# A change to a kernel

A Trainium2 kernel in raw Bass. Each change is traced through the code before it is run; then its result is given, and at the end why.

## The inputs

From the reference program:

~~~python
kernel_name = 'mk_flamingo_gated_d2_seqx_r4_8abd23'
~~~

The reference program's inputs, by name, type and shape:

~~~text
x: float32 [4, 1024, 256]
ctx_1024: float32 [4, 77, 256]
mask_BxS2_bk0: bool [4, 77]
g_xattn: float32 [2]
g_ffn: float32 [2]
L0_xattn_Wq: float32 [256, 256]
L0_xattn_bq: float32 [256]
L0_xattn_Wk: float32 [256, 256]
L0_xattn_bk: float32 [256]
L0_xattn_Wv: float32 [256, 256]
L0_xattn_bv: float32 [256]
L0_xattn_Wo: float32 [256, 256]
L0_xattn_bo: float32 [256]
L0_ffn_router_weight: float32 [8, 256]
L0_ffn_gate_up_proj: float32 [8, 256, 256]
L0_ffn_down_proj: float32 [8, 256, 128]
L0_ffn_shared_gate_w: float32 [512, 256]
L0_ffn_shared_up_w: float32 [512, 256]
L0_ffn_shared_down_w: float32 [256, 512]
L0_ffn_shared_expert_gate_w: float32 [1, 256]
L1_xattn_W_Q: float32 [256, 1024]
L1_xattn_W_K: float32 [256, 1024]
L1_xattn_W_V: float32 [256, 1024]
L1_xattn_W_O: float32 [1024, 256]
L1_ffn_gate_w: float32 [32, 256]
L1_ffn_w_gate_up: float32 [32, 256, 256]
L1_ffn_w_down: float32 [32, 128, 256]
L1_ffn_shared_w_gate_up: float32 [256, 256]
L1_ffn_shared_w_down: float32 [128, 256]
~~~

## The kernel

This version passes the check below. Parts that the changes do not touch are left out, as marked.

~~~python
from contextlib import ExitStack
import numpy as np
import concourse.bass as bass
from concourse import mybir
ALU = mybir.AluOpType
ACT = mybir.ActivationFunctionType
AX = mybir.AxisListType
F32 = mybir.dt.float32
BF16 = mybir.dt.bfloat16
I32 = mybir.dt.int32
F32R = mybir.dt.float32r
P = 128
B, L, D = 4, 1024, 256
S = 77
T = B * L
TILES = T // P
CHUNK = 512
CT = CHUNK // P
CHUNKS = T // CHUNK
KD = D // P
# ... lines 21 to 27 left out
BLOCKS = T * K0 // (2 * P) + E0 - 1
# ... lines 29 to 31 left out
HS = H1 * S
EPS = 1e-5
E1, K1, CAP = 32, 4, 256
SLOTS = E1 * CAP
ROW = 292
ROW0 = 260
# ... lines 38 to 44 stand in the diff
        return
    eng.wait_ge(sem, value)
def wait_apart(eng, sem, value, passed):
    if isinstance(value, int):
        want(eng, sem, value)
# ... lines 50 to 52 left out
class Chain:
# ... lines 54 to 63 left out
    def mark(self, ins):
        ins.then_inc(self.sem, 1)
        if self.i is None:
# ... lines 67 to 74 left out
def build(nc, io):
    root = ExitStack()
    with root:
# ... lines 78 to 107 left out
        ln_xn, ln_T, ln_xT = sem("ln_xn"), sem("ln_T"), sem("ln_xT")
        mt_ones, mt_in = sem("mt_ones"), [sem("mt_in0"), sem("mt_in1")]
        ap_mm, ap_out = sem("ap_mm"), sem("ap_out")
        QB = CHUNKS
        st_d = nc.dram_tensor("st_d", (B, S, 2 * L), F32, kind="Internal").ap()
# ... lines 113 to 120 stand in the diff
        acc_d = nc.dram_tensor("acc_d", (T + 2 * P, D), F32, kind="Internal").ap()
        out = io["out"]
        x_v = io["x"].rearrange("(n p) d -> p n d", p=P)
        out_stored = sem("out_stored")
        out_v = out[0:T, :].rearrange("(n p) d -> p n d", p=P)
# ... lines 126 to 138 left out
        def ln_norm_job(dve, q, c, par):
# ... lines 140 to 142 left out
            for t in range(CT):
                dve.tensor_scalar(xn[:, par, t, :], x[:, bass.ds(tile0 + t, 1), :], mv[:, par, t, 0:1],
                                  rstd[:, par, t:t + 1], ALU.subtract, ALU.mult).then_inc(ln_xn, 1)
# ... lines 146 to 162 left out
        def normalise_job(dve, c):
# ... lines 164 to 167 left out
            for t in range(CT):
                src = x[:, c * CT + t, :].rearrange("p (a n) -> p a n", a=1).broadcast_to([P, K0, D])
                dve.tensor_scalar(rows[:, t, :, 0:D], src, mv[:, c % 2, t, 0:1], rstd[:, c % 2, t:t + 1],
                                  ALU.subtract, ALU.mult).then_inc(ln_xn, 1)
# ... lines 172 to 186 left out
        def ln_evict_job(act, q, par):
            act.wait_ge(ln_T, q + 1)
            for k in range(KD):
                act.activation(xnT[:, par, k, :], bank[:, k, :], ACT.Copy).then_inc(ln_xT, 1)
        one = ExitStack()
        with one:
# ... lines 193 to 236 left out
            skew_in, uv_mm, uv_out = [sem("skew_in0"), sem("skew_in1")], sem("uv_mm"), sem("uv_out")
# ... lines 238 to 247 left out
            FOLD = ((6, 7), (2, 3))
            with nc.Block() as block:
                @block.sync
                def _(sp):
                    def load_x(c):
                        sp.dma_start(x[:, c * CT:(c + 1) * CT, :], x_v[:, c * CT:(c + 1) * CT, :]).then_inc(x_in[c], 16)
                    def load_heads(m):
                        want(sp, f1_mm, 8 * (m - NH + 1))
                        cols = slice(m * P, (m + 1) * P)
                        for w, src in ((wk1, "wk1"), (wv1, "wv1")):
                            sp.dma_start(w[:, m % NH, :, :], io[src].rearrange("(k p) n -> p k n", p=P)[:, :, cols])\
                               .then_inc(w1_in[m % NH], 16)
                        for w, src in ((wqT1, "wqT1"), (wo1, "wo1")):
                            sp.dma_start(w[:, m % NH, :], io[src][cols, :]).then_inc(w1_in[m % NH], 16)
                    def store_heads(m):
# ... lines 263 to 265 left out
                        for b in range(B):
                            sp.dma_start(wqk_d[b].rearrange("(k p) n -> p k n", p=P)[:, :, 2 * m * S:2 * (m + 1) * S],
                                          wqk1[:, m % 2, :, b, :]).then_inc(qk1_stored[m % 2], 16)
                        sp.wait_ge(f1_out, 8 * m + 8)
                        for hh in range(2):
                            h = 2 * m + hh
                            sp.dma_start(vwo_d[:, h * S:(h + 1) * S, :].rearrange("b s n -> s b n"),
# ... lines 273 to 297 left out
                    for c in range(CHUNKS):
                        b, half = c // 2, c % 2
                        sp.wait_ge(s_out, c + 1)
                        for copy in range(2):
                            sp.dma_start(st_d[b, :, copy * L + half * CHUNK:copy * L + (half + 1) * CHUNK],
                                         sT[:, half, :]).then_inc(s_stored[half], 16)
                        if half:
                            for par in range(2):
                                sp.wait_ge(s_stored[par], 32 * (b + 1))
                            want(sp, uv_mm, b - 1)
# ... lines 308 to 325 left out
                def _(pool):
# ... lines 327 to 334 left out
                    def last_column(m):
                        pool.wait_ge(w1_in[m % NH], 64 * (m // NH + 1))
                        pool.tensor_scalar(wqT1[:, m % NH, 0:D - 1], wqT1[:, m % NH, 0:D - 1], wqT1[:, m % NH, D - 1:D], None,
                                           ALU.subtract).then_inc(wq_ready, 1)
# ... lines 339 to 349 left out
                def _(act):
# ... lines 351 to 367 left out
                    def keys_values(m):
                        act.wait_ge(kv1_mm, 2 * m + 1)
                        want(act, f1_mm, 8 * (m - 1))
                        act.activation(kT1[:, m % 2, :], bank[:, 4, 0:BS], ACT.Copy, scale=-DK ** -0.5).then_inc(k1_out, 1)
                        act.wait_ge(kv1_mm, 2 * m + 2)
                        act.activation(vT1[:, m % 2, :], bank[:, 5, 0:BS], ACT.Copy).then_inc(v1_out, 1)
                    def fold_heads(m):
                        want(act, qk1_stored[m % 2], 16 * B * (m // 2))
                        want(act, vo1_stored[m % 2], 16 * 2 * (m // 2))
                        for n in range(8):
                            i, hh = n // 2 % 2, n % 2
                            act.wait_ge(f1_mm, 8 * m + n + 1)
                            if n < 4:
                                act.activation(wqk1[0:P - i, m % 2, i, :, hh * S:(hh + 1) * S],
                                               bank[0:P - i, FOLD[i][hh], 0:BS].rearrange("p (b s) -> p b s", b=B), ACT.Copy)\
                                   .then_inc(f1_out, 1)
                            else:
                                act.activation(vwo1[:, m % 2, hh, 2 * i:2 * i + 2, :],
                                               bank[0:S, FOLD[i][hh], :].rearrange("p (b n) -> p b n", b=2), ACT.Copy,
# ... lines 387 to 406 left out
                def _(dve):
# ... lines 408 to 433 left out
                    dve.wait_ge(uv_mm, B)
                    uv = bank[:, 3, 0:B * 16].rearrange("p (b c u) -> p c b u", b=B, u=2)
                    dve.tensor_copy(sumU[:], uv[:, :, :, 0]).then_inc(uv_out, 1)
                    dve.tensor_copy(difV[:], uv[:, :, :, 1]).then_inc(uv_out, 1)
# ... lines 438 to 445 left out
                    step(dve.scalar_tensor_tensor(mean[:, CHUNK + 1:L], even[:, CHUNK + 1:L], c4,
                                                  odd[:, CHUNK - 1:0:-1], ALU.mult, ALU.subtract))
# ... lines 448 to 463 left out
                def _(pe):
# ... lines 465 to 513 left out
                    def fold_heads(m):
# ... lines 515 to 517 left out
                        heads = (slice(0, DK), slice(DK, 2 * DK))
# ... lines 519 to 525 left out
                        for i in range(B // 2):
                            want(pe, f1_out, 8 * m + 2 * i + 2)
                            for b in range(2):
                                at = slice((2 * i + b) * S, (2 * i + b + 1) * S)
                                for hh, rows in enumerate(heads):
                                    half = pe.matmul(bank[0:S, FOLD[i][hh], b * D:(b + 1) * D], vT1[rows, m % 2, at],
                                                     wo1[rows, m % NH, :], start=True, stop=True)
                                    if b == 1:
                                        half.then_inc(f1_mm, 1)
                    def delay_sums(b):
# ... lines 536 to 541 left out
                        last.then_inc(uv_mm, 1)
                    def correlation():
                        pe.wait_ge(uv_out, 2)
# ... lines 545 to 578 left out
        scores0 = sb("first_scores", [P, 2 * KD * HS], F32R, at=between, side="right")
        wqk_in = sem("wqk_in")
        def load_scores(sp, b, to):
            for low, src in enumerate((wqk_hi_d, wqk_lo_d)):
                sp.dma_start(to[:, low * KD * HS:(low + 1) * KD * HS].bitcast(F32).rearrange("p (k n) -> p k n", k=KD),
                             src[b].rearrange("(k p) n -> p k n", p=P)).then_inc(wqk_in, 16)
        two = ExitStack()
        with two:
# ... lines 587 to 589 left out
            shared_hi, shared_lo = (scores0[:, low * KD * SU * 2 * P:(low + 1) * KD * SU * 2 * P]
                                    .rearrange("p (k n) -> p k n", k=KD) for low in range(2))
# ... lines 592 to 627 left out
            blk = sb("block_numbers", [1, BLOCKS], at=two)
# ... lines 629 to 633 left out
            reach = sb("reached", [1, BLOCKS, E0], at=two)
            reached = sb("reached_start", [1, BLOCKS, E0], at=two)
            owner = sb("owner", [1, BLOCKS], at=two)
            begin = sb("begin", [1, BLOCKS], at=two)
            rowf = sb("row_f", [1, BLOCKS], at=two)
            ownf = sb("owner_f", [1, BLOCKS], at=two)
            idle = sb("idle_block", [1, BLOCKS], at=two)
            clrf = sb("clear_f", [1, E0], at=two)
            rowtab = sb("row_table", [1, BLOCKS], I32, at=two)
            owntab = sb("owner_table", [1, BLOCKS], I32, at=two)
# ... lines 644 to 650 left out
            part_in, PIN = skew_in, 64
            part_out, POUT = s_stored, 128
            part_hi_ready, PHI = uv_mm, B
            part_lo_ready, PLO = uv_out, 2
# ... lines 655 to 675 left out
            in_e, EIN = [qk1_stored[1], vo1_stored[1]], [256, 128]
            scattered = [*moved, *y0_in]
            U0 = SU * CHUNKS
            XT, XHI, LNT = 2 * (QB + CHUNKS), 2 * CHUNKS, QB + CHUNKS
            moved_to = [16 * CT * K0 * len(range(i, CHUNKS, 3)) for i in range(3)]
# ... lines 681 to 690 stand in the diff
                return rows0[:, 2 * (s % NX):2 * (s % NX) + 2, :]
            def y_rows(s, b):
                return x_rows(s)[:, b, 0:D]
            def of_block(buf, s):
                at = s // 2 % 2 * 2 * P
                return buf[:, s % 2, :, at:at + 2 * P]
            def dmas(q):
                return q // 2 + 1 + q % 2 * ((q + 1) // 6)
            def staged(q, low):
                low_at, high_at = ((wgu0[:, 0, :], wgu0[:, 1, :]), (wd0[:].rearrange("p u n -> p (u n)"), part_hi[:]))[q % 2]
                return low_at if low else high_at
            def width(q):
                return (2 * CHUNK, 2 * CHUNK, KD * (HS - 2 * CHUNK), 2 * CHUNK, 2 * CHUNK, CHUNK)[q % 6]
            def parts(q, wqk, vwo, at):
                b, j = q // 6, q % 6
                if j < 3:
                    w = width(q) // KD
                    cols = slice(j * CHUNK, j * CHUNK + w)
                    return [(wqk[b].rearrange("(k p) n -> p k n", p=P)[:, :, cols],
                             at[:, 0:KD * w].rearrange("p (k n) -> p k n", k=KD))]
                if j < 5:
                    rows = slice((j - 3) * CHUNK, (j - 2) * CHUNK)
                    return [(vwo[b, rows, :].rearrange("(j p) n -> p j n", p=P), at.rearrange("p (j n) -> p j n", n=D))]
                rest = HS - 2 * CHUNK - P
                return [(vwo[b, 2 * CHUNK:2 * CHUNK + P, :], at[:, 0:D]), (vwo[b, HS - rest:HS, :], at[0:rest, D:2 * D])]
            def pair(s):
                return s // 2 % 6
            with nc.Block() as block:
                @block.sync
                def _(sp):
                    def load_part(q):
                        if q < 2:
                            sp.wait_ge(w_lo_ready, 2)
                            sp.wait_ge(wd_lo_ready, 1)
                        else:
                            sp.wait_ge(part_out[q % 2], POUT + 32 * dmas(q - 2))
                        for src, dst in parts(q, wqk_d, vwo_d, staged(q, True)):
                            sp.dma_start(dst, src).then_inc(part_in[q % 2], 16)
# ... lines 729 to 748 left out
                    sp.wait_ge(z_done, 1)
                    clear_rows0(slice(PAD0, PAD0 + 2 * P))
                    for c in range(CHUNKS):
                        if c + 2 < CHUNKS:
                            sp.wait_ge(ap_mm, c + 1)
# ... lines 754 to 760 stand in the diff
                            sp.wait_ge(w_hi_ready, 3 + c + 1)
                            sp.wait_ge(w_lo_ready, 2 + c + 1)
                            expert_weights(c + 2)
                    sp.wait_ge(table_ready, TABLE + 1)
                    for e in range(E0):
                        first = sp.value_load(clrtab[0:1, e:e + 1], min_val=0, max_val=PAD0 - 2 * P)
                        clear_rows0(bass.ds(first, 2 * P))
                    sp.wait_ge(table_ready, TABLE + 2)
# ... lines 769 to 779 stand in the diff
                        sp.dma_start(x_rows(s), slots0_d[bass.ds(row, 2 * P), :].rearrange("(b p) w -> p b w", p=P))\
                          .then_inc(in_x[s % NX], 16)
                        if s == BLOCKS // 2 + 2:
                            clear(CHUNKS - 1)
                        if s == FIRST_SCORES:
                            sp.wait_ge(down_mm, U0)
                            load_scores(sp, 0, scores0)
                    for par in range(2):
                        sp.wait_ge(part_out[par], POUT + 32 * dmas(PIECES - 2 + par))
                    sp.wait_ge(cleared, 16 * (2 * CHUNKS + 1 + E0))
                @block.gpsimd
                def _(pool):
# ... lines 792 to 811 left out
                    pool.iota(blk[:], pattern=[[1, BLOCKS]], base=0, channel_multiplier=0,
                              allow_small_or_imprecise_dtypes=True).then_inc(consts0, 1)
                    pool.wait_ge(w_hi_ready, 3)
                    pool.tensor_tensor(wd_lo[:, E0 * D:], wd0[:].rearrange("p u n -> p (u n)"), wd_hi[:, E0 * D:].bitcast(F32),
                                       ALU.subtract).then_inc(wd_lo_ready, 1)
                    def low_part(c, u):
# ... lines 818 to 820 left out
                        pool.tensor_tensor(act_lo[:, u % 2, :], prod0[:, u % 2, :], act_hi[:, u % 2, :].bitcast(F32),
                                           ALU.subtract).then_inc(lo_ready, 1)
# ... lines 823 to 859 left out
                    for s in range(BLOCKS):
# ... lines 861 to 870 left out
                def _(act):
                    def evict(c):
                        act.wait_ge(ln_T, c + QB + 1)
                        want(act, up_mm, SU * (c - 1))
                        for k in range(KD):
                            act.activation(x_hi[:, c % 2, k, :], bank[:, k, :], ACT.Copy).then_inc(x_hi_ready, 1)
                    act.activation(wr_hi[:], wr0[:], ACT.Copy).then_inc(w_hi_ready, 1)
                    evict(0)
                    act.activation(shared_hi, wgu0[:], ACT.Copy).then_inc(w_hi_ready, 1)
                    act.activation(wd_hi[:, E0 * D:], wd0[:].rearrange("p u n -> p (u n)"), ACT.Copy).then_inc(w_hi_ready, 1)
# ... lines 881 to 889 left out
                    def high(c, u):
# ... lines 891 to 893 left out
                        act.activation(act_hi[:, u % 2, :], prod0[:, u % 2, :], ACT.Copy).then_inc(hi_ready, 1)
                    def split(e):
                        act.wait_ge(in_e[e % 2], EIN[e % 2] + 32 * (e // 2 + 1))
                        act.activation(wgu_hi[:, :, unit_cols(e)], wgu_e[:, e % 2, :, :], ACT.Copy)
                        act.activation(wd_hi[:, e * D:(e + 1) * D], wd_e[:, e % 2, :], ACT.Copy).then_inc(w_hi_ready, 1)
                    def part_high(q):
                        act.wait_ge(part_in[q % 2], PIN + 16 * dmas(q))
                        act.activation(staged(q, False)[:, 0:width(q)].bitcast(F32R), staged(q, True)[:, 0:width(q)], ACT.Copy)\
                           .then_inc(part_hi_ready, 1)
                    def store_part(q):
                        act.wait_ge(part_lo_ready, PLO + q + 1)
                        for low, wqk, vwo in ((False, wqk_hi_d, vwo_hi_d), (True, wqk_lo_d, vwo_lo_d)):
                            for dst, src in parts(q, wqk, vwo, staged(q, low)):
                                act.dma_start(dst, src).then_inc(part_out[q % 2], 16)
# ... lines 908 to 919 left out
                    high(0, 0)
                    normalise(1)
                    gated(0, 1)
                    high(0, 1)
                    for c in range(CHUNKS - 1):
# ... lines 925 to 928 left out
                        if c >= 1:
                            part_high(2 * c - 1)
                        gated(c, 3)
                        high(c, 2)
                        high(c, 3)
                        if c >= 1:
                            store_part(2 * c - 2)
                            store_part(2 * c - 1)
# ... lines 937 to 941 left out
                        if n < CHUNKS - 1:
                            tanh(n)
                        high(n, 0)
                        if n < CHUNKS - 1:
                            part_high(2 * c)
# ... lines 947 to 961 stand in the diff
                        act.activation(of_block(x_hi, s), bank[:, s % 2, :].rearrange("p (k t) -> p k t", k=KD), ACT.Copy)\
                           .then_inc(x_hi_ready, 1)
                    def block_silu(s):
                        act.wait_ge(gate_mm, U0 + s + 1)
                        act.wait_ge(prod_ready, U0 + s - 1)
# ... lines 967 to 969 left out
                    def block_hidden(s):
                        act.wait_ge(hT_mm, HT + s + 1)
                        act.wait_ge(down_mm, U0 + s - 1)
                        act.activation(act_hi[:, s % 2, 0:2 * P], bank[:, 6 + s % 2, 0:2 * P], ACT.Copy).then_inc(hi_ready, 1)
                    def block_out(s):
                        act.wait_ge(down_mm, U0 + s + 1)
                        act.activation(y_rows(s, 0), bank[:, 2 + s % 2, 0:D], ACT.Copy, scale=x_rows(s)[:, 0, D + 1:D + 2])\
# ... lines 977 to 979 left out
                    for s in range(BLOCKS + 2):
                        if s + 2 < BLOCKS:
                            block_rows(s + 2)
                        if s < BLOCKS:
                            block_silu(s)
                        if 1 <= s <= BLOCKS:
# ... lines 986 to 995 stand in the diff
                    def low_rows(c):
                        dve.wait_ge(x_hi_ready, 2 * c + 2)
                        want(dve, up_mm, SU * (c - 1))
                        for k in range(KD):
                            dve.tensor_tensor(x_lo[:, c % 2, k, :], bank[:, k, :], x_hi[:, c % 2, k, :].bitcast(F32),
                                              ALU.subtract).then_inc(ln_xT, 1)
# ... lines 1002 to 1005 left out
                    def route(c):
# ... lines 1007 to 1029 left out
                        dve.tensor_tensor(z[:, par, 0, :], v8[:, par, :, 0], v8[:, par, :, 1], ALU.subtract)
# ... lines 1031 to 1072 left out
                    def low_part(c, u):
# ... lines 1074 to 1077 left out
                        dve.tensor_tensor(act_lo[:, u % 2, :], prod0[:, u % 2, :], act_hi[:, u % 2, :].bitcast(F32),
                                          ALU.subtract).then_inc(lo_ready, 1)
# ... lines 1080 to 1087 left out
                    def split(e):
                        dve.wait_ge(w_hi_ready, 3 + e + 1)
                        dve.tensor_tensor(wgu_lo[:, :, unit_cols(e)], wgu_e[:, e % 2, :, :],
                                          wgu_hi[:, :, unit_cols(e)].bitcast(F32), ALU.subtract)
                        dve.tensor_tensor(wd_lo[:, e * D:(e + 1) * D], wd_e[:, e % 2, :],
                                          wd_hi[:, e * D:(e + 1) * D].bitcast(F32), ALU.subtract).then_inc(w_lo_ready, 1)
                    def part_low(q):
                        dve.wait_ge(part_hi_ready, PHI + q + 1)
                        at = staged(q, True)[:, 0:width(q)]
                        dve.tensor_tensor(at.bitcast(F32R), at, staged(q, False)[:, 0:width(q)], ALU.subtract)\
                           .then_inc(part_lo_ready, 1)
# ... lines 1099 to 1103 left out
                    grid = [1, BLOCKS, E0]
# ... lines 1105 to 1108 left out
                    def block_owners():
# ... lines 1110 to 1115 left out
                        step(dve.tensor_tensor(frm[:], incl[:], nblk[:], ALU.subtract))
                        step(dve.tensor_tensor(reach[:], per_block(blk[:]), per_expert(frm[:]), ALU.is_ge))
                        step(dve.tensor_reduce(owner[:], reach[:], AX.X, ALU.add))
                    def block_table():
# ... lines 1120 to 1125 left out
                        step(dve.tensor_tensor(begin[:], blk[:], begin[:], ALU.subtract))
# ... lines 1127 to 1132 left out
                    dve.tensor_tensor(wr_lo[:], wr0[:], wr_hi[:].bitcast(F32), ALU.subtract).then_inc(w_lo_ready, 1)
                    low_rows(0)
                    dve.wait_ge(w_hi_ready, 2)
                    dve.tensor_tensor(shared_lo, wgu0[:], shared_hi.bitcast(F32), ALU.subtract)\
                       .then_inc(w_lo_ready, 1)
                    for c in range(-1, CHUNKS - 1):
# ... lines 1139 to 1144 left out
                        if c >= 1:
                            part_low(2 * c - 2)
                        if a < CHUNKS and c >= 0:
                            add_attention_job(dve, a)
                        if c >= 1:
                            part_low(2 * c - 1)
# ... lines 1151 to 1170 left out
                            low_part(n, 0)
                        product(n, 1)
                        if n < CHUNKS - 1:
                            weigh(n)
                    c = CHUNKS - 1
# ... lines 1176 to 1187 stand in the diff
                        dve.tensor_tensor(of_block(x_lo, s), bank[:, s % 2, :].rearrange("p (k t) -> p k t", k=KD),
                                          of_block(x_hi, s).bitcast(F32), ALU.subtract).then_inc(ln_xT, 1)
                    def block_product(s):
                        dve.wait_ge(sg_ready, U0 + s + 1)
                        dve.wait_ge(lo_ready, U0 + s - 1)
# ... lines 1193 to 1196 left out
                    def block_hidden(s):
                        dve.wait_ge(hi_ready, U0 + s + 1)
                        dve.tensor_tensor(act_lo[:, s % 2, 0:2 * P], bank[:, 6 + s % 2, 0:2 * P],
                                          act_hi[:, s % 2, 0:2 * P].bitcast(F32), ALU.subtract).then_inc(lo_ready, 1)
# ... lines 1201 to 1206 left out
                    for s in range(BLOCKS + 2):
                        if s + 2 < BLOCKS:
                            block_rows(s + 2)
                        if s < BLOCKS:
                            block_product(s)
                        if 1 <= s <= BLOCKS:
# ... lines 1213 to 1220 stand in the diff
                        pe.matmul(to, a_hi, b_hi, start=start, stop=False)
                        pe.matmul(to, a_hi, b_lo, start=False, stop=False)
                        return pe.matmul(to, a_lo, b_hi, start=False, stop=stop)
                    def attention(c):
                        pe.wait_ge(ln_xT, 2 * (c - 1 + QB) + 2)
                        pe.wait_ge(rank_read, RREAD + max(c - 1, 1))
                        attention_job(pe, c)
                    def logits_of(c, t):
# ... lines 1229 to 1232 left out
                        for k in range(KD):
                            tok = slice(t * P, (t + 1) * P)
# ... lines 1235 to 1238 left out
                    def ranks(c):
                        pe.wait_ge(rank_ready, RANK + c + 1)
                        tiles = slice(c * CT, (c + 1) * CT)
# ... lines 1242 to 1248 left out
                    def gate_up(c, u, half):
                        g = SU * c + u
                        free, done, to = ((sg_ready, gate_mm, 4), (prod_ready, up_mm, 6))[half]
                        want(pe, free, g - 1)
                        cols = slice((2 * u + half) * P, (2 * u + half + 1) * P)
                        for k in range(KD):
                            last = product3(bank[:, to + u % 2, :], shared_hi[:, k, cols], shared_lo[:, k, cols],
                                            x_hi[:, c % 2, k, :], x_lo[:, c % 2, k, :], k == 0, k == KD - 1)
                        last.then_inc(done, 1)
                    def down(c, u, tiles):
                        g = SU * c + u
                        if tiles[0] == 0:
                            pe.wait_ge(lo_ready, g + 1)
                            if u == 0:
                                want(pe, chunk_added, c)
                                for half in range(2):
                                    pe.matmul(bank[:, 2 + half, :], onerow[0:1, :], zero0[0:1, :], start=True, stop=False)
                        cols = slice((E0 + u) * D, (E0 + u + 1) * D)
                        for t in tiles:
                            tok = slice(t * P, (t + 1) * P)
                            last = product3(bank[:, 2 + t // 2, (t % 2) * D:(t % 2 + 1) * D], act_hi[:, u % 2, tok],
                                            act_lo[:, u % 2, tok], wd_hi[:, cols], wd_lo[:, cols], False, u == SU - 1 and t % 2 == 1)
# ... lines 1271 to 1285 left out
                    for c in range(CHUNKS):
# ... lines 1287 to 1298 left out
                        for u in (2, 3):
                            for half in range(2):
                                if n < CHUNKS:
                                    logits_of(n, 2 * (u - 2) + half)
                                down(c, u, ALL[2 * half:2 * half + 2])
# ... lines 1304 to 1322 left out
                    def block_gate_up(s):
# ... lines 1324 to 1328 left out
                        for b in range(2):
                            tok = slice(b * P, (b + 1) * P)
# ... lines 1331 to 1340 left out
                    def block_down(s):
# ... lines 1342 to 1344 left out
                        hi, lo = (w[:, bass.ds(owners[s], D)] for w in (wd_hi, wd_lo))
                        for b in range(2):
                            tok = slice(b * P, (b + 1) * P)
                            last = product3(bank[:, 2 + s % 2, b * D:(b + 1) * D], act_hi[:, s % 2, tok], act_lo[:, s % 2, tok],
                                            hi, lo, True, True)
# ... lines 1350 to 1354 left out
                    for s in range(BLOCKS + 2):
                        if s == 2:
                            pe.wait_ge(chunk_added, CHUNKS)
                        if s + 2 < BLOCKS:
                            block_rows(s + 2)
                        if s < BLOCKS:
                            block_gate_up(s)
                        if 1 <= s <= BLOCKS:
# ... lines 1363 to 1371 left out
        JC = -(-HS // P)
        JL = HS - (JC - 1) * P
# ... lines 1374 to 1382 left out
        base4 = [16 + 16 * len(range(j, BLOCKS, NX)) for j in range(CHUNKS)]
# ... lines 1384 to 1387 left out
        def shared_up_job(pe, c):
# ... lines 1389 to 1391 left out
            for half in range(2):
                for k in range(KD):
                    last = pe.matmul(bank[:, at + half, :], sgu[:, k, half * P:(half + 1) * P],
# ... lines 1395 to 1420 left out
        with three:
            SPLIT = [(0, 6), (6, 6), (12, 4)]
            HP = SPLIT[2][0]
            values0 = sb("even_values", [P, 2 * JC * D], F32R, at=three)
            values1 = sb("odd_values", [P, 2 * JC * D], F32R, at=three)
            scores1 = sb("odd_scores", [P, 2 * KD * HS], F32R, at=three)
            def wqk_part(b, low):
# ... lines 1428 to 1433 stand in the diff
            ebase = sb("ebase", [1, E1], BF16, at=three)
            full = sb("full", [P, E1], at=three)
            outrow = sb("outrow", [P, TILES], I32, at=three)
            y0 = xbT[:, KD - 1, T - CT * K0 * D:].rearrange("p (n k d) -> p n k d", n=CT, k=K0)
            ln = {}
# ... lines 1439 to 1448 left out
            att = sb("att", [P, 2, HS], at=three)
            attT_hi = sb("attT_hi", [P, JC * P], F32R, at=three)
            attT_lo = sb("attT_lo", [P, JC * P], F32R, at=three)
# ... lines 1452 to 1466 left out
            w3_in, vwo_in = sem("w3_in"), sem("vwo_in")
# ... lines 1468 to 1471 left out
            e_mm, mx_ready, exp_done, att_ready = sem("e_mm"), sem("mx_ready"), sem("exp_done"), sem("att_ready")
            at_T, at_out, av_mm, av_added = sem("at_T"), sem("at_out"), sem("av_mm"), sem("av_added")
# ... lines 1474 to 1491 left out
        with four:
# ... lines 1493 to 1507 left out
            def places(buf, q, chunks=1):
                return buf[:, q * CT:(q + chunks) * CT, :].rearrange("p (c j) d -> p c (j d)", j=CT)
            def shared_at(s, phase):
                c = EARLY_SHARED + (s - 10) // 8
                return c if s >= 10 and (s - 10) % 8 == phase and c < BEHIND_SHARED else None
# ... lines 1513 to 1536 left out
            with nc.Block() as block:
                @block.sync
                def _(sp):
                    y0_v = y0_d.rearrange("(n p k) d -> p n k d", p=P, k=K0)
                    def first_rows(n):
                        sp.dma_start(y0[:, n, :, :], y0_v[:, n, :, :]).then_inc(first_in[n], 16)
                    def load_values(b):
                        for low, src in enumerate((vwo_hi_d, vwo_lo_d)):
                            w = vwo_part(b, low)
# ... lines 1546 to 1551 stand in the diff
                        sp.dma_start(down, io["wd1"][e]).then_inc(arrived, 16)
                    for n in range(CT):
                        first_rows(n)
                    load_values(0)
                    sp.dma_start(wr1[:], io["wr1"].rearrange("(k p) n -> p k n", p=P)).then_inc(w3_in, 16)
                    sp.dma_start(sgu[:], io["sgu1"].rearrange("(k p) n -> p k n", p=P)).then_inc(w3_in, 16)
# ... lines 1558 to 1569 stand in the diff
                        if n > TILES - NB:
                            for e in AHEAD[3 * (n - TILES + NB - 1):3 * (n - TILES + NB)]:
                                load_expert(e, ahead_in)
                        sp.wait_ge(av_added, n + 1)
                        sp.dma_start(out_v[:, n, :], x[:, n, :]).then_inc(out_stored, 16)
# ... lines 1575 to 1593 left out
                def _(pool):
# ... lines 1595 to 1625 left out
                        pool.wait_ge(c3_zero, 1)
                        pool.affine_select(out=tri[:], in_=tri[:], compare_op=ALU.is_gt, fill=0.0, base=0,
                                           pattern=[[1, P]], channel_multiplier=-1).then_inc(c3, 1)
                    def step(n, par, scores, values, routes, dispatch):
                        if scores and n + 1 < TILES:
# ... lines 1631 to 1636 stand in the diff
                                add_experts(n // 2 * 2 + 2, n % 2)
                        if n == CHUNKS - 1:
                            add_experts(CHUNKS - 1, 1)
                        if dispatch:
                            pool.wait_ge(place_ready, n - 2)
# ... lines 1642 to 1664 left out
                def _(act):
                    def evict_a(n, par):
                        act.wait_ge(a_T, n + 1)
                        want(act, e_mm, 3 * (n - 1))
                        act.activation(xa_hi[:, par, :], bank[:, 6, D:2 * D], ACT.Copy).then_inc(a_hi, 1)
# ... lines 1670 to 1677 left out
                    def evict_att(n, g):
                        act.wait_ge(at_T, 3 * n + (g + 1))
                        want(act, av_mm, n)
                        if g < 2:
                            act.activation(attT_hi[:, 4 * g * P:4 * (g + 1) * P], bank[:, 3 + g, :], ACT.Copy).then_inc(at_hi, 1)
                        else:
                            act.activation(attT_hi[:, 8 * P:9 * P], bank[:, 3, 0:P], ACT.Copy)
                            act.activation(attT_hi[0:JL, 9 * P:10 * P], bank[0:JL, 3, P:2 * P], ACT.Copy).then_inc(at_hi, 1)
                    def exps(n, par, a):
                        h0, count = SPLIT[a]
                        act.wait_ge(mx_ready, 3 * n + a + 1)
                        if a == 0:
                            want(act, last_ready, n - 1)
                        for i in range(count):
                            h = h0 + i
# ... lines 1693 to 1699 stand in the diff
                            evict_att(n - 1, 0)
                        if scores:
                            exps(n, par, 0)
                        if values:
                            evict_att(n - 1, 1)
                        if routes:
                            act.wait_ge(b_T, n - 1)
                            act.activation(xbT[:, :, (n - 2) * P:(n - 1) * P], bank[:, 5, D:2 * D].rearrange("p (k t) -> p k t", k=KD),
                                           ACT.Copy).then_inc(b_xT, 1)
# ... lines 1709 to 1722 left out
                    def step(s, j, transposed, hidden, output):
# ... lines 1724 to 1728 left out
                        if transposed:
                            act.wait_ge(g_T, s + 1)
                            want(act, g_mm, s - 1)
                            act.activation(xgT[:, j % 2, :, :].rearrange("p k t -> p (k t)"), bank[:, j % 2, :],
                                           ACT.Copy).then_inc(g_xT, 1)
                        if shared_at(s, 0) is not None:
# ... lines 1735 to 1739 left out
                def _(dve):
# ... lines 1741 to 1754 left out
                    def largest(n, par, a):
                        h, count = SPLIT[a]
                        dve.wait_ge(e_mm, 3 * n + a + 1)
# ... lines 1758 to 1760 left out
                    def low_a(n, par):
                        dve.wait_ge(a_hi, n + 1)
                        want(dve, e_mm, 3 * (n - 1))
                        dve.tensor_tensor(xa_lo[:, par, :], bank[:, 6, D:2 * D], xa_hi[:, par, :].bitcast(F32), ALU.subtract)\
                           .then_inc(a_xT, 1)
                    def low_att(n, g):
                        dve.wait_ge(at_hi, 3 * n + (g + 1))
                        want(dve, av_mm, n)
                        for j, w, p1 in ((4 * g, 4, P),) if g < 2 else ((8, 1, P), (9, 1, JL)):
                            cols = slice(j * P, (j + w) * P)
                            at = (j - 4 * g) % 4 * P
                            last = dve.tensor_tensor(attT_lo[0:p1, cols], bank[0:p1, 3 + g % 2, at:at + w * P],
                                                     attT_hi[0:p1, cols].bitcast(F32), ALU.subtract)
# ... lines 1774 to 1781 left out
                    def norm_b(n, par):
# ... lines 1783 to 1786 left out
                        dve.tensor_scalar(rows[:, n % 3, 0:D], tile(n), ln["b"]["mv"][:, par, 0:1], ln["b"]["rstd"][:, par, :],
                                          ALU.subtract, ALU.mult).then_inc(b_xn, 1)
# ... lines 1789 to 1797 left out
                    def step(n, par, scores, values, routes, dispatch):
# ... lines 1799 to 1802 left out
                        if added:
                            dve.wait_ge(av_mm, n - 1)
# ... lines 1805 to 1886 left out
                    def step(s, j, transposed, hidden, output):
# ... lines 1888 to 1904 left out
                        if shared_at(s, 0) is not None:
                            shared_hidden_job(dve, shared_at(s, 0))
                        if shared_at(s, 1) is not None:
# ... lines 1908 to 1921 left out
                def _(pe):
# ... lines 1923 to 1930 left out
                            last = pe.transpose(bank[:, 6, (KD + k) * P:(KD + k + 1) * P], xa[:, par, k * P:(k + 1) * P],
                                                ident[:])
                        last.then_inc(a_T, 1)
                    def first():
                        transpose_a(0, 0)
# ... lines 1936 to 1942 stand in the diff
                        cols = slice(h * S, (h + count) * S)
                        to = bank[:, a, 0:count * S]
                        for k in range(KD):
                            tok = slice(k * P, (k + 1) * P)
                            last = product3(to, xa_hi[:, par, tok], xa_lo[:, par, tok], wqk_part(n // 8, 0)[:, k, cols],
                                            wqk_part(n // 8, 1)[:, k, cols], k == 0, k == KD - 1)
                        last.then_inc(e_mm, 1)
                    def transpose_att(n, par, g):
# ... lines 1951 to 1953 left out
                            pe.wait_ge(last_ready, n + 1)
                        want(pe, at_out, 3 * n + (g - 1 if g != 1 else -1))
                        for j in range(4 * g, min(4 * g + 4, JC)):
                            w = min(P, HS - j * P)
                            last = pe.transpose(bank[0:w, 3 + g % 2, (j % 4) * P:(j % 4 + 1) * P],
# ... lines 1959 to 1965 stand in the diff
                                pe.wait_ge(at_out, 3 * n + (j // 4 + 1))
                            w = min(P, HS - j * P)
                            hi, lo = (vwo_part(n // 8, low)[0:w, j * D:(j + 1) * D] for low in range(2))
                            last = product3(bank[:, 5, 0:D], attT_hi[0:w, j * P:(j + 1) * P], attT_lo[0:w, j * P:(j + 1) * P],
                                            hi, lo, j == 0, j == JC - 1)
                        last.then_inc(av_mm, 1)
# ... lines 1972 to 2010 left out
                    def step(s, j, transposed, hidden, output):
# ... lines 2012 to 2021 left out
                        if hidden:
# ... lines 2023 to 2027 left out
                            for half in range(2):
                                for k in range(KD):
                                    last = pe.matmul(bank[:, 2 + q, half * CAP:(half + 1) * CAP],
                                                     gate_up[:, k, half * P:(half + 1) * P], xgT[:, q, k, :],
# ... lines 2032 to 2043 left out
                        if shared_at(s, 0) is not None:
                            shared_up_job(pe, shared_at(s, 0))
                        if shared_at(s, 1) is not None:
# ... lines 2047 to 2061 left out
def kernel(**inputs):
# ... lines 2063 to 2091 left out
    io = {k: nc.dram_tensor(f"in_{k}", v.shape, mybir.dt.from_np(v.dtype), kind="ExternalInput").ap()
          for k, v in arrays.items()}
    io["out"] = nc.dram_tensor("result", (T + 2 * P, D), F32, kind="ExternalOutput").ap()
# ... lines 2095 to 2097 left out
~~~

## The check

Each version is built for the chip and then run in the instruction-level simulator with its race detector on. The run must end, and the outputs must be finite and agree with the reference within bounds. A version can fail by a data race, a semaphore race, a deadlock, NaN or inf, wrong values, a read of memory that it has not written, or a refusal by the build. The simulator fills memory that was never written with NaN and refuses most reads of bytes that still belong to an earlier tile.

## Change 1, to the kernel above

~~~diff
--- before.py
+++ after.py
@@ -38,7 +38,7 @@
 NEG = -3.0e38
 SENTINEL = 3.3e38
 MASKED = 1.0e30
-PIECES = 6 * B
+PIECES = 12
 FAR = 1.0e6
 def want(eng, sem, value):
     if isinstance(value, int) and value <= 0:
@@ -113,8 +113,8 @@
         w_d = nc.dram_tensor("w_d", (B, WROW), F32, kind="Internal").ap()
         wqk_d = nc.dram_tensor("wqk_d", (B, D, HS), F32, kind="Internal").ap()
         vwo_d = nc.dram_tensor("vwo_d", (B, HS, D), F32, kind="Internal").ap()
-        wqk_hi_d, wqk_lo_d = (nc.dram_tensor(f"wqk_{part}_d", (B, D, HS), F32, kind="Internal").ap() for part in ("hi", "lo"))
-        vwo_hi_d, vwo_lo_d = (nc.dram_tensor(f"vwo_{part}_d", (B, HS, D), F32, kind="Internal").ap() for part in ("hi", "lo"))
+        wqk_hi_d, wqk_lo_d = (nc.dram_tensor(f"wqk_{part}_d", (B // 2, D, HS), F32, kind="Internal").ap() for part in ("hi", "lo"))
+        vwo_hi_d, vwo_lo_d = (nc.dram_tensor(f"vwo_{part}_d", (B // 2, HS, D), F32, kind="Internal").ap() for part in ("hi", "lo"))
         slots_d = nc.dram_tensor("slots_d", (CAP + SLOTS, ROW), F32, kind="Internal").ap()
         slots0_d = nc.dram_tensor("slots0_d", (PAD0 + 2 * P, ROW0), F32, kind="Internal").ap()
         y0_d = nc.dram_tensor("y0_d", (T * K0, D), F32, kind="Internal").ap()
@@ -681,10 +681,6 @@
             SCAT = moved_to + [0, 0, 0]
             scat_end = [SCAT[g] + 32 * sum(s // 2 % 6 == g for s in range(BLOCKS)) for g in range(6)]
             FIRST_SCORES = BLOCKS - 10
-            DENSE_PARTS = 2 * (CHUNKS - 1)
-            def block_part(s, phase):
-                q = DENSE_PARTS + s // 4
-                return q if s % 4 == phase and q < PIECES else None
             def unit_cols(u):
                 return slice(2 * u * P, 2 * (u + 1) * P)
             def x_rows(s):
@@ -754,7 +750,7 @@
                             shifted_job(sp, c + 2)
                         if c < CHUNKS - 1:
                             clear(c)
-                        if 2 * c < DENSE_PARTS:
+                        if 2 * c < PIECES:
                             load_part(2 * c)
                             load_part(2 * c + 1)
                         if c + 2 < E0:
@@ -769,11 +765,7 @@
                     for i in range(3):
                         sp.wait_ge(moved[i], moved_to[i])
                     sp.wait_ge(cleared, 16 * (2 * (CHUNKS - 1) + 1 + E0))
-                    for s in range(BLOCKS + 4):
-                        if s >= 4 and block_part(s - 4, 1) is not None:
-                            load_part(block_part(s - 4, 1))
-                        if s >= BLOCKS:
-                            continue
+                    for s in range(BLOCKS):
                         if s >= NX:
                             sp.wait_ge(scattered[pair(s)], SCAT[pair(s)] + 64 * (s // NX))
                         row = sp.value_load(rowtab[0:1, s:s + 1], min_val=0, max_val=PAD0)
@@ -947,15 +939,11 @@
                         gated(n, 1)
                         high(n, 1)
                     c = CHUNKS - 1
-                    part_high(2 * c - 2)
                     gated(c, 2)
                     high(c, 2)
                     split(c)
                     gated(c, 3)
                     high(c, 3)
-                    part_high(2 * c - 1)
-                    store_part(2 * c - 2)
-                    store_part(2 * c - 1)
                     def block_rows(s):
                         act.wait_ge(ln_T, LNT + s + 1)
                         want(act, gate_mm, U0 + s - 3)
@@ -986,10 +974,6 @@
                             block_hidden(s - 1)
                         if s >= 2:
                             block_out(s - 2)
-                        if block_part(s, 1) is not None:
-                            part_high(block_part(s, 1))
-                        if block_part(s, 3) is not None:
-                            store_part(block_part(s, 3))
                 @block.vector
                 def _(dve):
                     step = Chain(dve, d2, passed)
@@ -1176,12 +1160,10 @@
                     block_table()
                     low_part(c, 1)
                     product(c, 2)
-                    part_low(2 * c - 2)
                     low_part(c, 2)
                     split(c)
                     product(c, 3)
                     low_part(c, 3)
-                    part_low(2 * c - 1)
                     add_shared(c)
                     def block_rows(s):
                         dve.wait_ge(x_hi_ready, XHI + s + 1)
@@ -1213,8 +1195,6 @@
                             block_hidden(s - 1)
                         if s >= 2:
                             block_out(s - 2)
-                        if block_part(s, 2) is not None:
-                            part_low(block_part(s, 2))
                 @block.tensor
                 def _(pe):
                     def product3(to, a_hi, a_lo, b_hi, b_lo, start, stop):
@@ -1428,6 +1408,25 @@
                 return (scores0, scores1)[b % 2][:, low * KD * HS:(low + 1) * KD * HS].rearrange("p (k n) -> p k n", k=KD)
             def vwo_part(b, low):
                 return (values0, values1)[b % 2][:, low * JC * D:(low + 1) * JC * D]
+            fold_hi, FHI = uv_mm, B + PIECES
+            fold_lo, FLO = uv_out, 2 + PIECES
+            FOLD_PIECES = 7
+            def fold_piece(n):
+                b, i = n // 8 + 1, n % 8 - 2
+                if i < 0:
+                    b, i = b - 1, i + 8
+                if not B // 2 <= b < B or i >= FOLD_PIECES:
+                    return None
+                j = i % 3
+                if i < 3:
+                    buf, cols, p1 = (scores0, scores1)[b % 2], (0, 822, 1643, KD * HS), P
+                    at, half = slice(cols[j], cols[j + 1]), KD * HS
+                else:
+                    buf, half = (values0, values1)[b % 2], JC * D
+                    p1 = P if i < 6 else JL
+                    at = slice(3 * j * D, 3 * (j + 1) * D) if i < 6 else slice((JC - 1) * D, JC * D)
+                low = slice(half + at.start, half + at.stop)
+                return b, i, FOLD_PIECES * (b - B // 2) + i, buf[0:p1, at], buf[0:p1, low]
             wr1 = sb("wr1", [P, KD, E1], at=three)
             tri = sb("tri", [P, P], BF16, at=three)
             allone = sb("allone", [P, P], BF16, at=three)
@@ -1546,6 +1545,15 @@
                             sp.dma_start(w[:, 0:(JC - 1) * D].bitcast(F32).rearrange("p (j n) -> p j n", n=D),
                                          src[b, 0:(JC - 1) * P, :].rearrange("(j p) n -> p j n", p=P)).then_inc(vwo_in, 16)
                             sp.dma_start(w[0:JL, (JC - 1) * D:].bitcast(F32), src[b, (JC - 1) * P:HS, :]).then_inc(vwo_in, 16)
+                    def load_folded(b):
+                        want(sp, e_mm, 3 * 8 * (b - 1))
+                        sp.dma_start((scores0, scores1)[b % 2][:, KD * HS:].bitcast(F32).rearrange("p (k n) -> p k n", k=KD),
+                                     wqk_d[b].rearrange("(k p) n -> p k n", p=P)).then_inc(wqk_in, 16)
+                        want(sp, av_mm, 8 * (b - 1))
+                        w = vwo_part(b, 1)
+                        sp.dma_start(w[:, 0:(JC - 1) * D].bitcast(F32).rearrange("p (j n) -> p j n", n=D),
+                                     vwo_d[b, 0:(JC - 1) * P, :].rearrange("(j p) n -> p j n", p=P)).then_inc(vwo_in, 16)
+                        sp.dma_start(w[0:JL, (JC - 1) * D:].bitcast(F32), vwo_d[b, (JC - 1) * P:HS, :]).then_inc(vwo_in, 16)
                     def load_expert(e, arrived):
                         gate_up, down = expert_weights_of(e)
                         sp.dma_start(gate_up, io["wgu1"][e].rearrange("(k p) n -> p k n", p=P)).then_inc(arrived, 16)
@@ -1558,12 +1566,12 @@
                     sp.dma_start(sdn[:], io["sd1"]).then_inc(w3_in, 16)
                     for n in range(TILES):
                         b = n // 8 + 1
-                        if n % 8 == 2 and b < B:
-                            want(sp, e_mm, 3 * 8 * (b - 1))
-                            load_scores(sp, b, (scores0, scores1)[b % 2])
-                        if n % 8 == 4 and b < B:
-                            want(sp, av_mm, 8 * (b - 1))
-                            load_values(b)
+                        if n == 2:
+                            load_scores(sp, 1, scores1)
+                        if n == 4:
+                            load_values(1)
+                        if n % 8 == 0 and B // 2 <= b < B:
+                            load_folded(b)
                         if n == TILES - NB:
                             for e in range(NB):
                                 load_expert(e, in4[e])
@@ -1631,6 +1639,10 @@
                             rstd("a", n + 1, 1 - par)
                         if routes:
                             rstd("b", n - 2, par)
+                        if fold_piece(n) is not None:
+                            b, i, q, high, low = fold_piece(n)
+                            pool.wait_ge(fold_hi, FHI + q + 1)
+                            pool.tensor_tensor(low, low.bitcast(F32), high.bitcast(F32), ALU.subtract).then_inc(fold_lo, 1)
                         if n < CHUNKS - 1:
                             add_experts(*((n // 2 * 2 + 1, n % 2) if n < CHUNKS - 2 else (CHUNKS - 1, 0)))
                             if n < CHUNKS - 2:
@@ -1693,7 +1705,16 @@
                             last = act.activation(att[:, par, h * S:(h + 1) * S], bank[:, a, i * S:(i + 1) * S], ACT.Exp,
                                                   scale=-1.0, bias=mx[:, par, h:h + 1], accum_out=den[:, par, 0, h:h + 1])
                         last.then_inc(exp_done, 1)
+                    def split_folded(n):
+                        b, i, q, high, low = fold_piece(n)
+                        if i < 3:
+                            act.wait_ge(wqk_in, 64 + 16 * (b - 1))
+                        else:
+                            act.wait_ge(vwo_in, 128 + 32 * (b - 1))
+                        act.activation(high, low.bitcast(F32), ACT.Copy).then_inc(fold_hi, 1)
                     def step(n, par, scores, values, routes, dispatch):
+                        if fold_piece(n) is not None:
+                            split_folded(n)
                         if scores and n + 1 < TILES:
                             norm_a(n + 1, 1 - par)
                         if values:
@@ -1936,7 +1957,11 @@
                         pe.wait_ge(c3, 8)
                     def score(n, par, a):
                         if a == 0:
-                            pe.wait_ge(wqk_in, 32 * (n // 8 + 1))
+                            b = n // 8
+                            if b < B // 2:
+                                pe.wait_ge(wqk_in, 32 * (b + 1))
+                            else:
+                                pe.wait_ge(fold_lo, FLO + FOLD_PIECES * (b - B // 2) + 3)
                             pe.wait_ge(a_xT, n + 1)
                         want(pe, exp_done, 3 * n + a - 2)
                         h, count = SPLIT[a]
@@ -1959,7 +1984,11 @@
                                                 att[:, par, j * P:j * P + w], ident[:])
                         last.then_inc(at_T, 1)
                     def values_mm(n, par):
-                        pe.wait_ge(vwo_in, 64 * (n // 8 + 1))
+                        b = n // 8
+                        if b < B // 2:
+                            pe.wait_ge(vwo_in, 64 * (b + 1))
+                        else:
+                            pe.wait_ge(fold_lo, FLO + FOLD_PIECES * (b - B // 2 + 1))
                         want(pe, av_added, n)
                         for j in range(JC):
                             if j % 4 == 0:
~~~

### Trace

1. Hunks in order.
 - `PIECES` goes from 24 to 12, and `wqk_hi/lo_d` and `vwo_hi/lo_d` shrink to batches 0 and 1.
 - `DENSE_PARTS` and `block_part` go, with their uses on SP, ACT and DVE. The load condition becomes `2 * c < PIECES`.
 - The last dense chunk loses `part_high`, `store_part` and `part_low` for q = 12, 13.
 - New `fold_piece`, with `fold_hi` on `uv_mm` (base B + 12 = 16) and `fold_lo` on `uv_out` (base 14).
 - New `load_folded(b)` loads raw fp32 into the low halves of `scores*` and `values*`, raising `wqk_in` and `vwo_in`. It is issued at n = 8 and 16. The loads for batch 1 stay at n = 2 and 4.
 - Pool subtracts, ACT copies in `split_folded`, and PE waits on `fold_lo` for b >= 2.

2. Do the remaining 12 pieces cover batches 0 and 1? `parts` uses b = q // 6, so q = 0..11 gives b = 0, 1, inside the shrunken tensors. Loads run for c = 0..5, giving q 0..11. On DVE `part_low(2*c-2)` and `part_low(2*c-1)` run for c = 1..6, giving q 0..11. ACT's printed `part_high(2 * c - 1)` and its stores fit the same range. The final SP wait `dmas(PIECES - 2 + par)` names q = 10, 11. So `uv_mm` ends at 4 + 12 and `uv_out` at 2 + 12, equal to FHI and FLO on the printed increments.

3. `fold_piece` by hand. n = 0 gives b = 1, i = -2, remapped to b = 0, i = 6: None. n = 10 gives b = 2, i = 0; n = 15 gives i = 5; n = 16 gives b = 3, i = -2, remapped to b = 2, i = 6; n = 17 gives i = 7: None. n = 18..24 give b = 3, i = 0..6; n = 26 has b = 4: None. q runs 0..13 in order.

4. Coverage of bytes. HS = 16 * 77 = 1232, so KD*HS = 2464; the score cuts 0, 822, 1643, 2464 cover it. JC = 10 and JL = 1232 - 1152 = 80. Value pieces i = 3..5 cover 0..2304 on 128 partitions, and i = 6 covers 2304..2560 on 80 rows. PE reads `[0:w, ...]` with w = 80 for j = 9, so no unwritten row is read.

5. Does ACT overwrite a high half that PE still reads? For b = 2 the low load follows `want(sp, e_mm, 24)` and `want(sp, av_mm, 8)`, which cover tiles 0..7. ACT waits for that load with `wqk_in` at 64 + 16 = 80 and `vwo_in` at 128 + 32 = 160. Those are the full totals: 32 + 32 + 16 and 64 + 64 + 32. The ACT writes are therefore ordered behind the PE reads. b = 3 waits for 96 and 192, again full totals.

6. Pool: `pool.tensor_tensor(low, low.bitcast(F32), high.bitcast(F32), ALU.subtract)` has SBUF operands only, in the operand form of the existing `wd_lo` subtraction. It waits FHI + q + 1, which ACT raises with its copy. PE tile 16 needs `fold_lo` 17 (pieces at steps 10..12) for scores. Values need 21, whose last piece is in step 16, while ACT's step n treats the values of tile n - 1, so tile 16's values fall in step 17. `split_folded` waits only on DMA, and SP at n = 8 needs only tile 7 added. No cycle shows.

7. Can the earlier position of the load disturb waits that share its semaphore? Formerly batch 2's values were loaded at n = 12, after `sp.wait_ge(av_added, n + 1)` with n = 11. `av_added` 12 implies `values_mm(8)` had long passed its wait. Now `load_folded(2)` is issued at n = 8, where the last SP wait is `av_added` >= 8, i.e. tile 7 added, plus `av_mm` >= 8.

8. `values_mm(8)` has b = 1 < 2 and runs `pe.wait_ge(vwo_in, 64 * (b + 1))`, which is 128. The intended increments are 64 from batch 0 and 64 from `load_values(1)` issued at n = 4. Does any line order PE's passing of this wait before `load_folded(2)`? Tile 7 is added from `av_mm` = 8, the result of `values_mm(7)`. On PE the wait of `values_mm(8)` follows that matmul. PE may not have passed `vwo_in` >= 128 when DVE has added tile 7, SP sees `av_added` 8 and issues the two value DMAs of batch 2, worth +32.

9. Does any line show `load_values(1)` complete before that? SP does not wait for it. PE's earlier waits on `vwo_in`, tiles 0..7, are all for 64. ACT's first wait is 160, in step 13. `want(pe, av_added, n)` in `values_mm(8)` stands after the `vwo_in` wait and asks for av_added >= 8, the same event that releases SP, so it gives no order.

10. Might the shared SP queue order them? The Trainium skill's DMA page says completion is not FIFO per issuing engine. It also says two DMAs in flight on one semaphore can let a later DMA's engine completions fill an earlier one's count. So 128 may be made of 64 + part of batch 1 + part of batch 2, and PE could read `values1` before it has landed. The four batch 1 DMAs are issued four tiles earlier, so timing makes bad data unlikely, but no line forces it.

11. The `wqk_in` counterpart: `score(8, ...)` waits for 64. ACT's step order (exps of tile n between evictions of tile n - 1) suggests scores of tile 8 precede `values_mm(7)` on PE. PE's step lines are left out, so this one stays open. For batch 3 at n = 16, ACT's waits for 80 are passed by step 12. Its last 160 wait is in step 16, before it evicts tile 15's attention, so SP's `av_added` 16 comes after it.

12. Batch 1's loads at n = 2 and 4 lose only waits whose value was 0. By then `av_added` 2 and 4 mean PE has passed its first 32 and 64 waits. No new fault there.

13. Weighing: data coverage, baselines and progress hold on the printed lines. The fault met first is the PE wait for `vwo_in` >= 128 at tile 8, which batch 2's early increments can also meet. The data it guards would probably be there in a run, so a semaphore race report is expected rather than wrong values.

Verdict before the run: it fails with a semaphore race (chance of passing: 17 in 100).

### Result

The version failed with a semaphore race.

~~~text
SemaphoreRace: PE (I-14838) waits for semaphore $211 vwo_in >= 128, which can be met by SP (I-8477) (incremented it to 80), SP (I-8478) (incremented it to 96), SP (I-8479) (incremented it to 112), SP (I-8480) (incremented it to 128) and also by SP (I-8479) (incremented it to 112), SP (I-8480) (incremented it to 128), SP (I-8492) (incremented it to 144), SP (I-8493) (incremented it to 160): on hardware the wait may pass after either.
~~~

## Trying a fix

Steps 8 to 10 found it: the PE wait for `vwo_in` >= 128 belongs to `values_mm(8)`; SP I-8477 to I-8480 are batch 1's loads, I-8492 and I-8493 `load_folded(2)`'s. SP must see each earlier total before adding; `wqk_in` (step 11) needs the same.

~~~diff
--- before.py
+++ after.py
@@ -1547,7 +1547,9 @@
                             sp.dma_start(w[0:JL, (JC - 1) * D:].bitcast(F32), src[b, (JC - 1) * P:HS, :]).then_inc(vwo_in, 16)
                     def load_folded(b):
+                        sp.wait_ge(wqk_in, 64 + 16 * (b - 2))
                         want(sp, e_mm, 3 * 8 * (b - 1))
                         sp.dma_start((scores0, scores1)[b % 2][:, KD * HS:].bitcast(F32).rearrange("p (k n) -> p k n", k=KD),
                                      wqk_d[b].rearrange("(k p) n -> p k n", p=P)).then_inc(wqk_in, 16)
+                        sp.wait_ge(vwo_in, 128 + 32 * (b - 2))
                         want(sp, av_mm, 8 * (b - 1))
                         w = vwo_part(b, 1)
~~~

Before batch 2, SP sees `wqk_in` 64 and `vwo_in` 128; before batch 3, 80 and 160. Each is the full total issued so far, so later increments come after all those counted by PE and ACT. The waits need only DMAs already issued, so no cycle arises. The remaining risk is a fault hidden by the first one: left-out lines may reuse a semaphore whose final total the change altered, or use bytes of the folded buffers. Chance of passing: 83 in 100.

The patched version passed the check.

The pass confirms the cause for `vwo_in`; the patched version was not run on a chip. The patch cures the fault. It gives up the overlap of batch 1's loads with batch 2's. "SP must see each earlier total" is too strong: a semaphore of their own for the folded loads would also separate the counts. "`wqk_in` needs the same" is not shown, and is likely not so. ACT runs `exps(8, par, 0)` before `evict_att(7, 1)`, so tile 8's first scores, and with them PE's wait for `wqk_in` >= 64, likely come before `av_added` 8. Some lines of that chain are left out. No run tested the `wqk_in` wait or the batch 3 waits alone.

## Why change 1 failed

For a wait for at least a count, an increment it did not count is safe when ordered after the wait, or after the increments it counted; here batch 2's were ordered after neither. The Trainium skill's DMA page gives the hardware reason: DMAs in flight on one semaphore can fill each other's count. Before the change, batch 2's values were issued at n = 12, after `av_added` reached 12, long past the wait of `values_mm(8)`. A chip could read unlanded `values1`, though the earlier issue should make that unlikely.

The trace in hindsight. Steps 8 to 10 decided it, and they hold. The recounts of steps 2 to 4 and batch 2's former load at n = 12 hold too.

Step 11 left the `wqk_in` >= 64 counterpart open because PE's step lines are left out. The message does not name it, and ACT's printed order speaks against a race there. Lines of that chain are left out and no run tested it alone, so it is not settled. By the same step's ordering, the batch 3 loads came after the waits on the earlier totals already, so the patched version's waits there are likely more than was needed. The pass showed no second fault.

To carry over. When a DMA load is moved earlier but keeps a semaphore with cumulative waits, check that every consumer of the previous count has passed its wait before the new load is issued, or that the new load is ordered after all the increments of that count, for instance by a wait on the issuing engine. Ordering on the buffer's last reader does not by itself show either.
